# Conditioned mixing, convolution and FFN over nested seven-product matrix multiplications

A Trainium2 kernel in Tile, and a series of changes to it. Each change is traced through the code, then its result is given.

The kernel walks 56 steps `(r, g)`: seven rounds of `ROUNDS`, one per outer product of a seven-product scheme, times eight groups; `P5` covers steps 32 to 39. In each step TensorE forms inner products in the PSUM tiles kept in `banks`, and VectorE or ScalarE adds or copies them into `accs`, which are either `olds` loaded from `part_d` or a fresh tile. For a pair of groups, `multiply_third` and `multiply_more` replace some inner products by quarter products shared by both groups; fresh `P5` results wait in `folds` until `u1` and `u2` are added in a later step. All large tiles share tag `s` with 26 slots, GpSimd forms most of the operand sums, and Tile orders the engines from the recorded reads and writes. Mixing, convolution and a gathered FFN follow in the last round and after it.

## The inputs

The reference program's inputs, by name, type and shape:

~~~text
x: float32 [32, 128, 2048]
cond_128: float32 [32, 128]
fside_S_0: float32 [128]
L0_cond_W0: float32 [128, 128]
L0_cond_b0: float32 [128]
L0_cond_W1: float32 [128, 128]
L0_cond_b1: float32 [128]
L0_cond_W2: float32 [128, 8]
L0_cond_b2: float32 [8]
L0_cond_weight: float32 [8, 128, 128, 1]
L0_cond_bias_k: float32 [8, 128]
L0_ffn_W: float32 [2048, 2048]
L0_ffn_bias: float32 [2048]
L0_ffn_A: float32 [16, 16, 2048]
L0_ffn_Bf: float32 [16, 2048, 16]
L0_ffn_coeffs: float32 [16]
L0_ffn_scales: float32 [16]
L1_cond_weight: float32 [128, 32, 9]
L1_cond_c_weight: float32 [128, 128]
L1_ffn_up: float32 [16, 128, 512]
L1_ffn_down: float32 [16, 512, 128]
L1_ffn_perm: int32 [2048]
~~~

## The kernel

This version passes the check below. Parts that the changes do not touch are left out, as marked.

~~~python
from contextlib import ExitStack
import concourse.bass as bass
import concourse.tile as tile
from concourse import mybir
from concourse.masks import make_identity
from concourse._compat import with_exitstack
FP = mybir.dt.float32
I32 = mybir.dt.int32
AF = mybir.ActivationFunctionType
ALU = mybir.AluOpType
AX = mybir.AxisListType
PSUM = bass.MemoryType.PSUM
DRAM = bass.MemoryType.DRAM
P = 128
B = 32
L = 2048
QW = 512
KEXP = 8
GR = 4
GC = 32
TAPS = 9
NPH = 4
NK = 4
NM = QW // NK
NQ = QW // 2
NCH = L // P
NH = 16
MC = 4
GB = 4
NG = B // GB
GT = GB * P
SLOTS = 26
SMALLS = (
    ("cond", B), ("W0", P), ("b0", 1), ("W1", P), ("b1", 1), ("W2", KEXP), ("b2", KEXP),
    ("bias_k", KEXP), ("cw", GR * P), ("fside", GR),
)
ROUNDS = ("P1", "P2", "P6", "P7", "P5", "P3", "P4")
PAIRS = {
    "P1": (0, 1, 2, 3), "P2": (0, 1, 2, 3), "P6": (0, 1, 2, 3), "P7": (0, 1, 2, 3),
    "P5": (0, 1, 2, 3), "P3": (0, 1, 2, 3), "P4": (0,),
}
MORE = {"P6": (1,), "P7": (1, 2, 3), "P3": (1, 2, 3), "P5": (1,)}
MIXES = {
    "P1": (0, 0, 0, 0, 0, 0, 2, 5),
    "P2": (0, 2, 2, 2, 2, 2, 2, 2),
    "P6": (0, 2, 1, 2, 2, 2, 2, 2),
    "P7": (0, 2, 1, 2, 1, 2, 2, 1),
    "P5": (0, 1, 0, 1, 0, 1, 2, 2),
    "P3": (0, 2, 1, 2, 1, 2, 2, 2),
    "P4": (0,) * 8,
}
ENDS = ("P1", "P4")
EARLY = 2
@with_exitstack
def adaln_ffn_kernel(
    ctx: ExitStack,
    tc: tile.TileContext,
    x: bass.AP,
    xT: bass.AP,
    smalls: bass.AP,
    mixT: bass.AP,
    WT: bass.AP,
    fbias: bass.AP,
    A: bass.AP,
    BfT: bass.AP,
    coeffs: bass.AP,
    toep: bass.AP,
    ffw: bass.AP,
    perm: bass.AP,
    out: bass.AP,
):
    nc = tc.nc
    dram = ctx.enter_context(tc.tile_pool(name="dram", bufs=1, space=DRAM))
    const = ctx.enter_context(tc.tile_pool(name="const", bufs=1))
    agp = ctx.enter_context(tc.tile_pool(name="agp", bufs=2))
    big = ctx.enter_context(tc.tile_pool(name="big", bufs=SLOTS))
    psum = ctx.enter_context(tc.tile_pool(name="psum", bufs=1, space=PSUM))
    banks = [psum.tile([P, QW], FP, name=f"bank{i}", tag=f"bank{i}") for i in range(8)]
    def slot(name, shape=(P, L)):
        return big.tile(list(shape), FP, name=name, tag="s")
    def bank():
        return banks.pop(0)
    def done(*ps):
        banks.extend(ps)
    def halves(t):
        return [t[:, r * NQ : (r + 1) * NQ] for r in range(2)]
    def scratch(name, shape=(P, L)):
        return dram.tile(list(shape), FP, name=name, tag=name)
# ... lines 89 to 104 left out
    mix = const.tile([P, KEXP, P], FP, name="mix", tag="mix")
    att_bc = const.tile([P, B * KEXP], FP, name="att_bc", tag="att_bc")
    aggb = const.tile([P, B], FP, name="aggb", tag="aggb")
    ctxb = const.tile([P, GR, B], FP, name="ctxb", tag="ctxb")
    ctx34 = const.tile([P, GR, B], FP, name="ctx34", tag="ctx34")
    pos = const.tile([P, NH], I32, name="pos", tag="pos")
    row = const.tile([P, NH], I32, name="row", tag="row")
    orow = const.tile([P, NG, NH], I32, name="orow", tag="orow")
    wsc = const.tile([P, 2], FP, name="wsc", tag="wsc")
    cs = const.tile([P, 4], FP, name="cs", tag="cs")
    a_sb = [slot(f"a_sb{h}", (P, 4, 2, 2, P)) for h in range(2)]
    bf_sb = [slot(f"bf_sb{h}", (P, 2, 2, QW)) for h in range(2)]
    def a_load(h, k0, k1):
        nc.sync.dma_start(
            a_sb[h][:, k0:k1].rearrange("p k c t i -> p (k c t i)"),
            A[:, (4 * h + k0) * QW : (4 * h + k1) * QW],
        )
    def a_scale(h, k0, k1):
        for c in range(2):
            cols = a_sb[h][:, k0:k1, c]
            nc.vector.tensor_scalar(cols, cols, wsc[:, c : c + 1], None, ALU.mult)
    def b_load(h, q, o0=0, n=QW, eng=nc.sync):
        eng.dma_start(bf_sb[h][:, q, :, o0 : o0 + n], BfT[:, 2 * h + q, :, o0 : o0 + n])
    def warm_up():
        t = slot("warm", (P, QW))
        nc.vector.memset(t, 0.0)
        pw = bank()
        for n in (QW, QW, NQ):
            nc.tensor.matmul(pw[:, 0:n], lhsT=t[:, 0:P], rhs=t[:, 0:n], start=True, stop=True)
        done(pw)
    wsum = slot("wsum", (P, 2, 2, QW))
    def w_load(kh, oh, kc):
        t = slot(f"w_{kh}{oh}{kc}", (P, 2, 2, QW))
        nc.sync.dma_start(t.rearrange("p k o c -> p (k o c)"), WT[kh, oh, kc])
        return t
    def w_store(k, t, eng=nc.gpsimd):
        eng.dma_start(wb_d[k], t.rearrange("p k o c -> p (k o c)"))
    def w_make(k, t, between=lambda: None):
        kh, oh, kc = k
        for oi in range(2):
            for ki in range(2):
                pw = bank()
                n = QW // 2 if k == (0, 0, 0) and oi == 0 else QW
                for o0 in range(0, QW, n):
                    for c in range(2):
                        nc.tensor.matmul(
                            pw[:, o0 : o0 + n], lhsT=a_sb[kh][:, kc, c, ki],
                            rhs=bf_sb[oh][:, oi, c, o0 : o0 + n], start=(c == 0), stop=(c == 1),
                        )
                nc.vector.tensor_tensor(t[:, ki, oi], pw, t[:, ki, oi], ALU.add)
                done(pw)
                between()
        w_store(k, t)
    def a_combine(kh, tt):
        s = slot(f"sa_{kh}", (P, 4, 4, P))
        x11, x12, x21, x22 = (a_sb[kh][:, :, c, ki] for ki in range(2) for c in range(2))
        tt(s[:, 0], x21, x22, ALU.add)
        tt(s[:, 1], s[:, 0], x11, ALU.subtract)
        tt(s[:, 2], x11, x21, ALU.subtract)
        tt(s[:, 3], x12, s[:, 1], ALU.subtract)
        return {
            "P1": x11, "P2": x12, "P3": s[:, 3], "P4": x22,
            "P5": s[:, 0], "P6": s[:, 1], "P7": s[:, 2],
        }
    def b_combine(oh, tt):
        t = slot(f"tb_{oh}", (P, 4, QW))
        b11, b12, b21, b22 = (bf_sb[oh][:, oi, c] for c in range(2) for oi in range(2))
        parts = [
            (t[:, 0], b12, b11), (t[:, 1], b22, t[:, 0]), (t[:, 2], b22, b12), (t[:, 3], b21, t[:, 1])
        ]
        def part():
            if parts:
                tt(*parts.pop(0), ALU.subtract)
        return part, {
            "P1": b11, "P2": b21, "P3": b22, "P4": t[:, 3],
            "P5": t[:, 0], "P6": t[:, 1], "P7": t[:, 2],
        }
    def w_make_two(ks, ts, sa, tb):
        pxs, pys, pzs = ([bank() for _ in ks] for _ in range(3))
        def product(n, ps, first, last, ki, oi):
            for (_, _, kc), p, t in zip(ks, ps, ts):
                nc.tensor.matmul(
                    p, lhsT=sa[n][:, kc], rhs=tb[n], start=first, stop=last, skip_group_check=True
                )
                nc.vector.tensor_tensor(t[:, ki, oi], p, t[:, ki, oi], ALU.add)
        product("P1", pxs, True, False, 0, 0)
        product("P2", pzs, True, True, 0, 0)
        done(*pzs)
        product("P6", pxs, False, False, 0, 1)
        product("P5", pys, True, False, 1, 1)
        product("P7", pxs, False, False, 1, 1)
        product("P3", pys, False, True, 0, 1)
        done(*pys)
        product("P4", pxs, False, True, 1, 0)
# ... lines 199 to 201 left out
    def row_sums(oh, t):
        for ki in range(2):
            nc.vector.tensor_tensor(wsum[:, oh], wsum[:, oh], t[:, ki], ALU.add)
    def inner_weights(name, ts, between=lambda kc: None):
        t1, t2, t4 = (slot(f"{name}_t{k}", (P, 4, QW)) for k in (1, 2, 4))
        tt = nc.gpsimd.tensor_tensor
        for kc, t in enumerate(ts):
            between(kc)
            b11, b12, b21, b22 = (t[:, ki, oi] for ki in range(2) for oi in range(2))
            tt(t1[:, kc], b12, b11, ALU.subtract)
            tt(t2[:, kc], b22, t1[:, kc], ALU.subtract)
            tt(t4[:, kc], b21, t2[:, kc], ALU.subtract)
        for t in ts:
            tt(t[:, 0, 1], t[:, 1, 1], t[:, 0, 1], ALU.subtract)
        return {
            "t4": t4,
            "P1": [t[:, 0, 0] for t in ts], "P2": [t[:, 1, 0] for t in ts],
            "P3": [t[:, 1, 1] for t in ts], "P7": [t[:, 0, 1] for t in ts],
            "P4": [t4[:, kc] for kc in range(4)], "P5": [t1[:, kc] for kc in range(4)],
            "P6": [t2[:, kc] for kc in range(4)],
        }
    def x_load(g, tp, kh):
        t = slot(f"xt_{g}{tp}{kh}", (P, 2, 2, QW))
        nc.sync.dma_start(t.rearrange("p k s c -> p (k s c)"), xT[g, tp, kh])
        return t
    def part_load(n, g, shape=(P, 2, 2, QW)):
        t = slot(f"{n}_{g}", shape)
        nc.sync.dma_start(t.rearrange("p k s c -> p (k s c)"), part_d[n, g])
        return t
    def part_store(n, g, t, eng=nc.gpsimd):
        eng.dma_start(part_d[n, g], t.rearrange("p k s c -> p (k s c)"))
    def pieces(out, a, b, op):
        for i in range(2):
            for j in range(2):
                nc.gpsimd.tensor_tensor(out[:, i, j], a[:, i, j], b[:, i, j], op)
    def outer_sums(g, ts):
        b, a, c = ts
        pieces(b, b, a, ALU.add)
        if g < EARLY:
            part_store("s1", g, b)
        pieces(a, b, c, ALU.subtract)
        part_store("s2", g, a)
        return a
    def x_loads(r, g):
        if g < EARLY and r in ("P6", "P5"):
            return [part_load("s2" if r == "P6" else "s1", g)]
        return {
            "P1": lambda: [x_load(g, 0, 0)],
            "P2": lambda: [x_load(g, 0, 1)],
            "P6": lambda: [x_load(g, 1, 0), x_load(g, 1, 1), x_load(g, 0, 0)],
            "P7": lambda: [x_load(g, 0, 0), x_load(g, 1, 0)],
            "P5": lambda: [x_load(g, 1, 0), x_load(g, 1, 1)],
            "P4": lambda: [x_load(g, 1, 1)],
            "P3": lambda: [x_load(g, 0, 1), part_load("s2", g)],
        }[r]()
    def x_combine(r, g, ts):
        a = ts[0]
        tt = nc.gpsimd.tensor_tensor
        if r == "P6" and len(ts) > 1:
            a = outer_sums(g, ts)
        if r in ("P7", "P5", "P3") and len(ts) > 1:
            pieces(a, a, ts[1], ALU.add if r == "P5" else ALU.subtract)
        xa[steps.index((r, g))] = a
        s = ss[steps.index((r, g))] = slot(f"s_{r}{g}", (P, 4, QW))
        a11, a12, a21, a22 = a[:, 0, 0], a[:, 1, 0], a[:, 0, 1], a[:, 1, 1]
        tt(s[:, 0], a21, a22, ALU.add)
# ... lines 268 to 270 left out
        return {
            "P1": a11, "P2": a12, "P3": s[:, 3], "P4": a22,
            "P5": s[:, 0], "P6": s[:, 1], "P7": s[:, 2],
        }
    xa, ss = {}, {}
    ADDED = {
        "P1": [(None, "p1")],
        "P2": [("p1", "c00")],
        "P6": [("p1", "u1")],
        "P7": [("u1", "u2")],
        "P5": [("u1", "u3"), ("u2", "c11")],
        "P4": [("u2", "c10")],
        "P3": [("u3", "c01")],
    }
    def multiply(r, g, lhs, rhs, olds, between):
        px, py, pz = bank(), bank(), bank()
        accs = olds if olds[0] is not None else [slot(f"m_{r}{g}", (P, 2, 2, QW))]
        fresh = set()
        def add(si, oi, ps):
            for acc in accs:
                to = acc[:, si, oi]
                if olds[0] is not None or (si, oi) in fresh:
                    nc.vector.tensor_tensor(to, ps, to, ALU.add)
                else:
                    nc.scalar.copy(to, ps)
            fresh.add((si, oi))
        def product(k, ps, first, last):
            for kc in range(4):
                nc.tensor.matmul(
                    ps, lhsT=lhs[k][:, bass.ts(kc, P)], rhs=rhs[k][kc],
                    start=first and kc == 0, stop=last and kc == 3, skip_group_check=True,
                )
# ... lines 303 to 314 left out
        between(3)
        product("P7", px, False, False)
        add(1, 1, px)
        between(4)
        product("P3", py, False, True)
        add(0, 1, py)
        done(py)
# ... lines 322 to 324 left out
        done(px)
        for (_, new), acc in zip(ADDED[r], accs):
            part_store(new, g, acc, nc.sync)
    def third_weights(name, rhs):
        others, quarters = [], []
        for i, k in enumerate(("P2", "P4")):
            t = slot(f"{name}_q{i}", (P, 4, 2, NQ))
            q = {"P1": [], "P2": [], "P3": [], "P4": [], "P5": [], "P6": [], "P7": []}
            for kc in range(2):
                (r11, r12), (r21, r22) = (halves(rhs[k][2 * h + kc]) for h in range(2))
# ... lines 335 to 353 left out
    def in_pair(r, g):
        return g // 2 in PAIRS[r]
    rest = []
    def third_inputs(i, eng, later=False):
# ... lines 358 to 363 left out
        rest.append((t[:, 1], t[:, 0], x11, ALU.subtract))
        if not later:
            sums_rest(eng, 2)
        rest.append((t[:, 2], x11, x21, ALU.subtract))
        rest.append((t[:, 3], x12, t[:, 1], ALU.subtract))
        if eng is nc.gpsimd:
            sums_rest(eng)
        return {
            "P1": x11, "P2": x12, "P3": t[:, 3], "P4": x22,
            "P5": t[:, 0], "P6": t[:, 1], "P7": t[:, 2],
        }
    def sums_rest(eng, n=4):
        for _ in range(min(n, len(rest))):
            eng.tensor_tensor(*rest.pop(0))
    def more_weights(name, rhs):
        quarters, ops = [], []
        for i, k in enumerate(("P3", "P7")):
            t = slot(f"{name}_v{i}", (P, 4, 2, NQ))
            q = {"P1": [], "P2": [], "P3": [], "P4": [], "P5": [], "P6": [], "P7": []}
            for kc in range(2):
                (r11, r12), (r21, r22) = (halves(rhs[k][2 * h + kc]) for h in range(2))
# ... lines 385 to 392 left out
            nc.gpsimd.tensor_tensor(*op, ALU.subtract)
        return quarters, ops[8:]
    def more_inputs(i):
        (x11, x12), (x21, x22) = (
            [ss[n][:, 2:4, h * NQ : (h + 1) * NQ] for h in range(2)] for n in (i, i + 1)
        )
        tt = nc.gpsimd.tensor_tensor
        t = slot(f"sv_{i}", (P, 4, 2, NQ))
        tt(t[:, 0], x21, x22, ALU.add)
        tt(t[:, 1], t[:, 0], x11, ALU.subtract)
        tt(t[:, 2], x11, x21, ALU.subtract)
        tt(t[:, 3], x12, t[:, 1], ALU.subtract)
        return {
            "P1": x11, "P2": x12, "P3": t[:, 3], "P4": x22,
            "P5": t[:, 0], "P6": t[:, 1], "P7": t[:, 2],
        }
    def in_more(r, g):
        return g // 2 in MORE.get(r, ())
    def multiply_more(r, g, lhs, rhs, accs, between, families):
        px, py = bank(), bank()
        fresh = accs[0] is None
        early = not fresh
        if fresh:
            accs = [slot(f"m_{r}{g}", (P, 2, 2, QW))]
        untouched = [(si, oi) for si in range(2) for oi in range(2)] if fresh else []
        if g % 2 == 0:
            both = [accs]
            held.extend((both, {}, {}))
        both, *sums = held
        if g % 2:
            both.append(accs)
        def add(ps, *to):
            for si, oi in to:
                for acc in accs:
                    if (si, oi) in untouched:
                        untouched.remove((si, oi))
                        nc.scalar.copy(acc[:, si, oi], ps)
                    else:
                        nc.vector.tensor_tensor(acc[:, si, oi], ps, acc[:, si, oi], ALU.add)
        def product(k, ps, first, last):
            for kc in range(4):
                nc.tensor.matmul(
                    ps, lhsT=lhs[k][:, bass.ts(kc, P)], rhs=rhs[k][kc],
                    start=first and kc == 0, stop=last and kc == 3, skip_group_check=True,
                )
        def quarter(n, k):
            quarters, x = families[n]
            qs = sums[n]
            if k in ("P1", "P5", "P2"):
                qs[k] = bank()
            ps = qs[{"P6": "P1", "P7": "P1", "P4": "P1", "P3": "P5"}.get(k, k)]
            first, last = k in ("P1", "P2", "P5"), k in ("P2", "P3", "P4")
            for i, out in enumerate(halves(ps)):
                for kc in range(2):
                    nc.tensor.matmul(
                        out, lhsT=x[k][:, 1 - i if n else i, bass.ts(kc, P)],
                        rhs=quarters[i][k][kc],
                        start=first and i == 0 and kc == 0, stop=last and i == 1 and kc == 1,
                        skip_group_check=True,
                    )
            b, h = {
                "P1": (0, 0), "P2": (0, 0), "P6": (0, 1), "P5": (1, 1), "P7": (1, 1),
                "P3": (0, 1), "P4": (1, 0),
            }[k]
            cols = slice(h * NQ, (h + 1) * NQ)
            for acc in both[b]:
                part = acc[:, :, n, cols]
                nc.vector.tensor_tensor(
                    part, ps.rearrange("p (s n) -> p s n", s=2), part, ALU.add
                )
                if n:
                    part = acc[:, 1, 0, cols]
                    nc.vector.tensor_tensor(part, ps[:, NQ : 2 * NQ], part, ALU.add)
            if last:
                done(ps)
        def quarters_of(*nks, now=True):
            if g % 2 and now:
                for n, k in nks:
                    quarter(n, k)
        product("P1", px, True, False)
        add(px, (0, 0))
        between(0)
        quarters_of((0, "P6"), (0, "P5"), now=early)
        if g % 2:
            sums_rest(nc.vector)
        product("P5", py, True, True)
        add(py, (1, 1), (0, 1))
        done(py)
        between(1)
        quarters_of((1, "P6"), (0, "P7"), now=early)
        product("P6", px, False, True)
        add(px, (0, 1), (1, 1), (1, 0))
        done(px)
        between(2)
        if g % 2 == 0:
            quarter(0, "P1")
            quarter(0, "P2")
            between(3)
            quarter(1, "P1")
            between(4)
            quarter(1, "P2")
            between(5)
            return
        quarters_of((0, "P6"), (0, "P5"), (0, "P7"), now=fresh)
        quarters_of((1, "P6"), now=fresh)
        quarters_of((1, "P5"), (0, "P3"))
        between(3)
        quarters_of((1, "P7"), (0, "P4"))
        between(4)
        quarters_of((1, "P3"))
        between(5)
        quarters_of((1, "P4"))
        held.clear()
        if fresh:
            folds.extend((g - 1 + b, accs[0]) for b, accs in enumerate(both))
            return
        for b, accs in enumerate(both):
            for (_, new), acc in zip(ADDED[r], accs):
                part_store(new, g - 1 + b, acc, nc.sync)
    def multiply_third(r, g, lhs, rhs, olds, between, quarters, sq):
        px, py = bank(), bank()
        accs = olds if olds[0] is not None else [slot(f"m_{r}{g}", (P, 2, 2, QW))]
        fresh = set()
        if sq:
            both = [held.pop(), accs]
        def add(si, oi, ps):
            for acc in accs:
                to = acc[:, si, oi]
                if olds[0] is not None or (si, oi) in fresh:
                    nc.vector.tensor_tensor(to, ps, to, ALU.add)
                else:
                    nc.scalar.copy(to, ps)
            fresh.add((si, oi))
        def product(k, ps, first, last):
            for kc in range(4):
                nc.tensor.matmul(
                    ps, lhsT=lhs[k][:, bass.ts(kc, P)], rhs=rhs[k][kc],
                    start=first and kc == 0, stop=last and kc == 3, skip_group_check=True,
                )
        def quarter(k, to):
            if k in ("P1", "P5", "P2"):
                qs[k] = bank()
            ps = qs[{"P6": "P1", "P7": "P1", "P4": "P1", "P3": "P5"}.get(k, k)]
            first, last = k in ("P1", "P2", "P5"), k in ("P2", "P3", "P4")
            for i, out in enumerate(halves(ps)):
                for kc in range(2):
                    nc.tensor.matmul(
                        out, lhsT=sq[k][:, i, bass.ts(kc, P)], rhs=quarters[i][k][kc],
                        start=first and i == 0 and kc == 0, stop=last and i == 1 and kc == 1,
                        skip_group_check=True,
                    )
            b, h = to
            for acc in both[b]:
                part = acc[:, :, 0, h * NQ : (h + 1) * NQ]
                nc.vector.tensor_tensor(
                    part, ps.rearrange("p (s n) -> p s n", s=2), part, ALU.add
                )
            if last:
                done(ps)
        qs = {}
        turns = [
            (("P1", (0, 0)), ("P2", (0, 0))), (("P6", (0, 1)), ("P5", (1, 1))),
            (("P7", (1, 1)), ("P3", (0, 1))), (("P4", (1, 0)),),
        ]
        def turn(n, now):
            if sq and now:
                for k, to in turns[n]:
                    quarter(k, to)
        early = r not in ENDS and olds[0] is not None
        product("P1", px, True, False)
        add(0, 0, px)
        between(0)
        turn(0, early)
        if sq:
            sums_rest(nc.vector)
        product("P5", py, True, False)
        add(1, 1, py)
        between(1)
        turn(1, early)
        product("P6", px, False, False)
        add(0, 1, px)
        between(2)
        turn(2, early)
        product("P3", py, False, True)
        add(0, 1, py)
        done(py)
        between(3)
        turn(3, early)
        product("P7", px, False, True)
        add(1, 1, px)
        add(1, 0, px)
        done(px)
        turn(0, not early)
        between(4)
        turn(1, not early)
        turn(2, not early)
        between(5)
        turn(3, not early)
        if not sq:
            held.append(accs)
            return
        if r == "P5" and olds[0] is None:
            folds.extend((g - 1 + b, accs[0]) for b, accs in enumerate(both))
            return
        for b, accs in enumerate(both):
            for (_, new), acc in zip(ADDED[r], accs):
                part_store(new, g - 1 + b, acc, nc.scalar if (r, g) == ("P1", 5) else nc.sync)
    held, folds = [], []
    def outer_weights(r, kc):
        def get(d):
            t = slot(f"wo_{r}{kc}", (P, 2, 2, QW))
            nc.sync.dma_start(t.rearrange("p k o c -> p (k o c)"), d)
            return t
        def w(kh, oh):
            return wb_d[kh, oh, kc]
        srcs = {
            "P6": [w(1, 1), w(0, 1), w(0, 0)],
            "P7": [w(1, 1), w(0, 1)],
            "P5": [w(0, 1), w(0, 0)],
            "P4": [w(1, 0), t2_d[kc]],
            "P3": [w(1, 1)],
        }[r]
        ts = [get(d) for d in srcs]
        def combine():
            if len(ts) > 1:
                pieces(ts[0], ts[0], ts[1], ALU.subtract)
            if len(ts) > 2:
                pieces(ts[0], ts[0], ts[2], ALU.add)
                nc.gpsimd.dma_start(t2_d[kc], ts[0].rearrange("p k o c -> p (k o c)"))
            return ts[0]
        return combine
    ags = {}
    late, ins, pms, xgs, x1ts, va, vb, hts, open_ = {}, {}, {}, {}, {}, {}, {}, {}, {}
    def mixed_kernel(b, ks):
        if ks[0] == 0:
            ags[b] = agp.tile([P, P], FP, name=f"ags_{b}", tag="ag")
        ag = ags[b]
        for k in ks:
            att = att_bc[:, b * KEXP + k : b * KEXP + k + 1]
            if k == 0:
                nc.vector.tensor_scalar(ag, mix[:, 0], att, None, ALU.mult)
            else:
                nc.vector.scalar_tensor_tensor(ag, mix[:, k], att, ag, ALU.mult, ALU.add)
        if ks[-1] == KEXP - 1:
            nc.scalar.dma_start(ag_d[b // NCH][:, bass.ts(b % NCH, P)], ags.pop(b))
    def mix_loads(b):
        g, tp, s = b // GB, b % GB // 2, b % 2
        ag = agp.tile([P, P], FP, name=f"agl_{b}", tag="ag")
# ... lines 641 to 650 left out
    def mix_bias(b):
        xt = ins[b][1]
        for f in range(NPH):
            nc.gpsimd.tensor_tensor(xt[:, f], xt[:, f], late["fb"][:, f], ALU.add)
    def mix_begin(b):
        pms[b] = [bank() for f in range(NPH)]
        for f, pm in enumerate(pms[b]):
            nc.scalar.mul(pm, late["w1"][:, f], aggb[:, b : b + 1])
    def mix_work(b):
        u, xt, ag = ins.pop(b)
        c, j = divmod(b, 2)
        if j == 0:
            xgs[c] = [slot(f"xg_{c}_{i}", (P, 2, 2, QW)) for i in range(2)]
        for f, pm in enumerate(pms.pop(b)):
            nc.tensor.matmul(
                pm, lhsT=ag, rhs=u[:, f], start=False, stop=True, skip_group_check=True
# ... lines 667 to 673 left out
    def store(c, o, h, t):
        g, j = c // 2, c % 2
        nc.sync.dma_start(
            hx_d[g][:, o, j * 2 * P : (j + 1) * 2 * P].rearrange(
                "(p h s) t -> p h s t", h=2, s=2 * NM // GC
            )[:, h],
            t.rearrange("p k s j r c -> p (k s) (j r c)"),
        )
    def rows_tile(name):
        return slot(name, (P, 2, NM // GC, 2, GR, GC))
    def rows(t, k, i, v):
        for r in range(2):
            nc.vector.transpose(
                t[:, k, :, :, 2 * i + r].rearrange("p s j c -> p j s c"),
                v[:, r].rearrange("p j (s c) -> p j s c", c=GC),
            )
# ... lines 690 to 702 left out
    def conv_inputs(c, i, part):
# ... lines 704 to 709 left out
        if part < 2:
# ... lines 711 to 720 left out
            if part == 0:
# ... lines 722 to 724 left out
                stt(v[2], o1, 2.0, e1, ALU.mult, ALU.add)
            else:
                tt(v[1], e0, o0, ALU.subtract)
                stt(v[3], o1, -2.0, e1, ALU.mult, ALU.add)
        else:
            v0, v5 = (vb[c][:, i, q].rearrange("p (r m) -> p r m", r=4) for q in range(2))
            stt(v0, d[1], -5.0, d[3], ALU.mult, ALU.add)
# ... lines 732 to 735 left out
    def conv_product(ps, k, i, v, first, last):
        for r, (out, rhs) in enumerate(zip(halves(ps), halves(v))):
            w = late["tw"][:, k - 1] if 1 <= k <= 4 else late["te"][:, k // 5]
            nc.tensor.matmul(
                out, lhsT=w[:, 2 * i + r], rhs=rhs,
                start=first and r == 0, stop=last and r == 1, skip_group_check=True,
            )
    def biased(out, ps, c, i, bias, scale):
        for r in range(2):
            for j in range(2):
                part = slice((2 * r + j) * NM, (2 * r + j + 1) * NM)
                b = 2 * c + j
                nc.scalar.activation(
                    out[:, part], ps[:, part], AF.Identity,
                    bias=bias[:, 2 * i + r, b : b + 1], scale=scale,
                )
    def conv_tile(n):
        return late["cv"][:, n]
    def conv_begin(c, i):
        px, py = bank(), bank()
        v = va[c, i]
        conv_product(px, 1, i, v[:, 0], True, False)
        conv_product(py, 3, i, v[:, 2], True, False)
        q, s = conv_tile(0), conv_tile(1)
        biased(q, px, c, i, ctxb, 2.0)
        nc.scalar.mul(s, py, 2.0)
        open_[c, i] = px, py, q, s
    def conv_middle(c, i):
        px, py, q, s = open_[c, i]
        v = va[c, i]
        conv_product(px, 2, i, v[:, 1], False, False)
        conv_product(py, 4, i, v[:, 3], False, True)
        r = conv_tile(2)
        biased(r, py, c, i, ctxb, 2.0)
        nc.vector.tensor_tensor(q, q, px, ALU.subtract)
        nc.vector.tensor_tensor(s, s, py, ALU.subtract)
        nc.vector.tensor_tensor(v[:, 2], px, r, ALU.add)
        done(py)
        open_[c, i] = px, q, s, r
# ... lines 775 to 787 left out
    def conv_rows(c, i):
        if i == 0:
            hts[c] = [rows_tile(f"ht_{c}{h}") for h in range(2)]
        y = va.pop((c, i))
        for k in (1, 2, 3, 0):
            rows(hts[c][k // 2], k % 2, i, y[:, k].rearrange("p (r j m) -> p r j m", r=2, j=2))
        if i == 1:
            for h, t in enumerate(hts.pop(c)):
                store(c, 0, h, t)
    def stage(k, f):
        for c in range(B // 2):
            n = k - (8 * c - 21)
            if -2 <= n <= 9:
                f(c, n)
    def stage_first(c, n):
        if n in (-2, 1):
            mix_loads(2 * c + (n == 1))
        if n in (-1, 2):
            mix_bias(2 * c + (n == 2))
    def stage_second(c, n):
        if n in (6, 9):
            conv_middle(c, int(n == 9))
        if n in (5, 8):
            conv_inputs(c, int(n == 8), 1)
        if n in (0, 2):
            mix_begin(2 * c + n // 2)
    def stage_third(k):
        stage(k, third_products)
        stage(k, third_rest)
    def third_products(c, n):
        if n in (5, 8):
            conv_begin(c, int(n == 8))
        if n in (6, 9):
            conv_end(c, int(n == 9))
        if n in (0, 2):
            mix_work(2 * c + n // 2)
    def third_rest(c, n):
        if n in (6, 9):
            conv_rows(c, int(n == 9))
        if n == 3:
            residual_rows(c, 0, 0)
            residual_rows(c, 0, 1)
        if n in (4, 5, 7, 8):
            conv_inputs(c, int(n > 5), 2 * (n in (5, 8)))
        if n in (4, 5):
            residual_rows(c, 1, n - 4)
        if n == 8:
            xgs.pop(c)
    ws = []
    t_ring, gl_ring = [], []
    def rings():
        for i in range(3):
            t = slot(f"t_{i}", (P, 2, 2, GT))
            t_ring.extend(t[:, j] for j in range(2))
        for i in range(2):
            t = slot(f"gl_{i}", (P, MC, GT))
            gl_ring.extend(t[:, m] for m in range(MC))
    def gather(g, h, t):
        nc.gpsimd.indirect_dma_start(
            out=t.rearrange("p k t -> p (k t)"), out_offset=None,
            in_=hx_d[g].rearrange("l k t -> l (k t)"),
            in_offset=bass.IndirectOffsetOnAxis(ap=row[:, h : h + 1], axis=0),
        )
    def gather_two(k):
        for i in range(2):
            ts[k + i] = t_ring.pop(0)
            gather(*heads[k + i], ts[k + i])
    def ffn_up(g, h, t):
        gl = [gl_ring.pop(0) for m in range(MC)]
        w = ws[h // 2][:, h % 2]
        for m in range(MC):
            pu = bank()
            nc.tensor.matmul(
                pu, lhsT=w[:, m * P : (m + 1) * P], rhs=t[:, 0], start=True, stop=True
            )
            nc.scalar.activation(gl[m], pu, AF.Gelu)
            done(pu)
        return gl
    def ffn_down(g, h, gl, t):
        pd = bank()
        w = ws[h // 2][:, h % 2]
        for m in range(MC):
# ... lines 870 to 872 left out
            )
        gl_ring.extend(gl)
        nc.vector.tensor_tensor(t[:, 1], pd, t[:, 1], ALU.add)
        done(pd)
# ... lines 877 to 881 left out
    def pair(k):
        t = slot(f"ws{k}", (P, 2, 8 * P))
        nc.sync.dma_start(t.rearrange("p h w -> p (h w)"), ffw[k])
        ws.append(t)
    def late_loads():
        late["cv"] = slot("cv", (P, NPH, QW))
        late["tw"] = slot("tw_l", (P, 4, GR, P))
        nc.sync.dma_start(late["tw"].rearrange("p k r c -> p (k r c)"), tw_d)
        late["w1"] = slot("w1", (P, NPH, QW))
        nc.sync.dma_start(late["w1"].rearrange("p f n -> p (f n)"), w1_d.to_broadcast([P, L]))
        late["fb"] = slot("fb", (P, NPH, QW))
        nc.sync.dma_start(
            late["fb"].rearrange("p f n -> p (f n)"), fbias.to_broadcast([P, L])
        )
# ... lines 896 to 898 left out
        def take(rows, cols):
            used[0] += cols
            return sm[0:rows, used[0] - cols : used[0]]
# ... lines 902 to 1028 left out
    ]
    steps = [(r, g) for r in ROUNDS for g in range(NG)]
    warm_up()
    nc.scalar.dma_start(cs, coeffs)
# ... lines 1033 to 1053 left out
    def make_first(kc):
        t = first[kc]
        if kc == 3:
            w_make(blocks[kc], t, part)
        else:
            w_make(blocks[kc], t)
        made.append(blocks[kc])
        if kc == 2:
            lhs[0] = x_combine(*steps[0], xs.pop(0))
        nc.gpsimd.tensor_tensor(wsum[:, 0, 1], wsum[:, 0, 1], t[:, 0, 1], ALU.add)
    rhs = inner_weights("P1", first, make_first)
    a_load(1, 0, 4)
    unsummed, unsummed_first = [], list(first)
    olds = {}
    chain = small()
    nxt, waiting, ts, quarter_ops, more_ops = {}, {}, {}, [], []
    mixes = [(b, k) for b in range(B) for k in range(KEXP)]
    heads = [(g, h) for g in range(NG) for h in range(NH)]
    def olds_load(i):
        r, g = steps[i]
        olds[i] = [None] if r == "P5" and g < 6 else [old and part_load(old, g) for old, _ in ADDED[r]]
    for i, (r, g) in enumerate(steps):
        ri = i // NG
        last_round = ri + 1 == len(ROUNDS)
        if i + 1 < len(steps):
            if i + 1 not in xs:
                xs[i + 1] = x_loads(*steps[i + 1])
            if not last_round:
                lhs[i + 1] = x_combine(*steps[i + 1], xs.pop(i + 1))
                if g == 2 * PAIRS[r][0]:
                    quarters, quarter_ops = third_weights(r, rhs)
                if in_pair(r, g) and g % 2 == 0 and g > 0:
                    if r != "P6":
                        sq = third_inputs(i, nc.gpsimd)
                    elif in_more(r, g):
                        sq = third_inputs(i, nc.vector, True)
                if in_more(r, g) and g % 2 == 0:
                    sv = more_inputs(i)
                if r in MORE and g == 2 * MORE[r][0] - 1:
                    more, more_ops = more_weights(r, rhs)
        if i == 0:
            olds_load(0)
        if i + 1 < len(steps) and not last_round and i != NG - 1:
            olds_load(i + 1)
        fold = folds.pop(0) if folds else None
        if fold:
            fold += ([part_load(old, fold[0]) for old, _ in ADDED["P5"]],)
        ahead = i + 2 < len(steps) and ri > 0 and not last_round
        if ahead and steps[i + 2][0] not in ("P6", "P5"):
            xs[i + 2] = x_loads(*steps[i + 2])
        if g == NG - (1 if ri else 2) and ri < len(ROUNDS) - 1:
            nxt = inner_weights(ROUNDS[ri + 1], [nxt[kc] for kc in range(4)])
        if ri == 0:
            ks = blocks[4 + 2 * g : 6 + 2 * g]
            if ks:
                two = [wt.pop(k) for k in ks]
                w_make_two(ks, two, sa[ks[0][0]], tb[ks[0][1]])
                made.extend(ks)
                if g == 1:
                    a_scale(1, 0, 4)
                    sa[1] = a_combine(1, nc.gpsimd.tensor_tensor)
                if g == 3:
                    part, tb[0] = b_combine(0, nc.gpsimd.tensor_tensor)
                    for _ in range(4):
                        part()
                for k, t in zip(ks, two):
                    unsummed.append((k[1], t))
                    if k[:2] == (1, 0):
                        nxt[k[2]] = t
# ... lines 1123 to 1135 left out
        if last_round:
            stage(k0, stage_first)
        k_early = g if r == "P2" else -1
        if 0 <= k_early < EARLY:
            early_x = [x_load(k_early, *k) for k in ((1, 0), (1, 1), (0, 0))]
        def between(j):
            if j == 3 and 0 <= k_early < EARLY:
                outer_sums(k_early, early_x)
            b = (ri - 1) * (NG - 2) + g + 1 if ri > 0 else g - (NG - 2)
            if j < 4:
                for _ in range(MIXES[r][g]):
                    if mixes:
                        b, k = mixes.pop(0)
                        mixed_kernel(b, (k,))
            if ri == 0 and j == 2:
                for k in blocks[6 + 2 * g : 8 + 2 * g]:
                    wt[k] = w_load(*k)
            if i and j < 4 and quarter_ops:
                nc.vector.tensor_tensor(*quarter_ops.pop(0), ALU.subtract)
            if j < 4 and more_ops:
                nc.vector.tensor_tensor(*more_ops.pop(0), ALU.subtract)
            if fold and j > 1:
                n, si = divmod(j - 2, 2)
                t = fold[2][n]
                nc.vector.tensor_tensor(t[:, si], t[:, si], fold[1][:, si], ALU.add)
                if si:
                    part_store(ADDED["P5"][n][1], fold[0], t, nc.scalar)
            if i == NG - 1 and j == 3:
                olds_load(i + 1)
            if j == 3 and ahead and steps[i + 2][0] in ("P6", "P5"):
                xs[i + 2] = x_loads(*steps[i + 2])
            if ri == 0 and unsummed and (j in (1, 3) and (i, j) != (1, 3) or (i, j) == (3, 2)):
                row_sums(*unsummed.pop())
            if (i, j) in ((2, 5), (3, 0), (3, 4), (4, 0)) and unsummed_first:
                t = unsummed_first.pop(0)
                tt = nc.vector.tensor_tensor
                tt(wsum[:, 0, 0], wsum[:, 0, 0], t[:, 0, 0], ALU.add)
                tt(wsum[:, 0], wsum[:, 0], t[:, 1], ALU.add)
            if last_round:
                if j == 1 and i + 1 < len(steps):
                    lhs[i + 1] = x_combine(*steps[i + 1], xs.pop(i + 1))
                    olds_load(i + 1)
                if j == 4 and i + 2 < len(steps):
                    xs[i + 2] = x_loads(*steps[i + 2])
                if j in (2, 4):
                    stage(k0 + j // 2, stage_first)
                if j % 2:
                    stage_third(k0 + j // 2)
                else:
                    stage(k0 + j // 2, stage_second)
        if in_more(r, g):
            multiply_more(
                r, g, lhs.pop(i), rhs, olds.pop(i), between, ((quarters, sq), (more, sv))
            )
        elif in_pair(r, g):
            multiply_third(
                r, g, lhs.pop(i), rhs, olds.pop(i), between, quarters, sq if g % 2 else None
            )
        else:
            multiply(r, g, lhs.pop(i), rhs, olds.pop(i), between)
        xa.pop(i - 1, None)
        ss.pop(i - 1, None)
        if in_more(r, g) and r == "P6":
            sums_rest(nc.vector, 2)
        elif in_pair(r, g) and g % 2 == 0 and (g == 0 or r == "P6" or last_round):
            sq = third_inputs(i, nc.gpsimd if r in ENDS else nc.vector)
        next(chain, None)
        if i > 4:
# ... lines 1204 to 1209 left out
        if g == NG - 1 and ri + 1 < len(ROUNDS):
            rhs = nxt
            nxt = {}
    assert not mixes
    before = None
    for k, (g, h) in enumerate(heads):
        if k % 2 == 0 and k + 2 < len(heads):
            gather_two(k + 2)
# ... lines 1218 to 1222 left out
        stage(k, stage_second)
        if before is not None:
            ffn_down(*before)
        stage_third(k)
        before = (g, h, gl, t)
    ffn_down(*before)
def kernel(**inputs):
# ... lines 1230 to 1243 left out
    A = a["L0_ffn_A"].reshape(2, P, 2, 2, 4, P)
    BfT = a["L0_ffn_Bf"].transpose(0, 2, 1).reshape(2, P, L)
    WT = a["L0_ffn_W"].T[:, order].reshape(2, 2, 4, P, 2, 2, QW)
# ... lines 1247 to 1250 left out
    smalls = {
# ... lines 1252 to 1257 left out
        "b2": np.tile(a["L0_cond_b2"], (P, 1)),
        "bias_k": a["L0_cond_bias_k"].T[chan],
        "cw": np.tile(cw1, (1, 1, NPH, 1)),
        "fside": np.tile(a["fside_S_0"].reshape(GR, GC).T, (NPH, 1)),
# ... lines 1262 to 1280 left out
    for name, v in laid.items():
        v = np.ascontiguousarray(v)
        arrays[f"in_{name}"] = v
        args.append(
            nc.dram_tensor(f"in_{name}", v.shape, mybir.dt.from_np(v.dtype), kind="ExternalInput").ap()
        )
    args.append(nc.dram_tensor("out_0", (NG * L, GT), FP, kind="ExternalOutput").ap())
# ... lines 1288 to 1293 left out
~~~

## The check

Each version is built for the chip and then run in the instruction-level simulator with its race detector on. The run must end, and the outputs must be finite and agree with the reference within bounds. A version can fail by a data race (a PSUM bank conflict among them), a semaphore race, a deadlock, NaN or inf, wrong values, a read of memory that it has not written, or a refusal by the build. The simulator fills memory that was never written with NaN and refuses most reads of bytes that still belong to an earlier tile. Tile gives a tile its slot at its first write; tiles of one tag take their slots in the order in which the code first writes them, while other ready work may be reordered; a deadlock over slots is found when the kernel is built.

## Change 1, to the kernel above

~~~diff
--- before.py
+++ after.py
@@ -39,7 +39,7 @@
     "P1": (0, 1, 2, 3), "P2": (0, 1, 2, 3), "P6": (0, 1, 2, 3), "P7": (0, 1, 2, 3),
     "P5": (0, 1, 2, 3), "P3": (0, 1, 2, 3), "P4": (0,),
 }
-MORE = {"P6": (1,), "P7": (1, 2, 3), "P3": (1, 2, 3), "P5": (1,)}
+MORE = {"P6": (1,), "P7": (1, 2, 3), "P3": (1, 2, 3)}
 MIXES = {
     "P1": (0, 0, 0, 0, 0, 0, 2, 5),
     "P2": (0, 2, 2, 2, 2, 2, 2, 2),
@@ -558,7 +558,7 @@
             if sq and now:
                 for k, to in turns[n]:
                     quarter(k, to)
-        early = r not in ENDS and olds[0] is not None
+        early = r not in ENDS and r != "P5"
         product("P1", px, True, False)
         add(0, 0, px)
         between(0)
@@ -1071,7 +1071,7 @@
     heads = [(g, h) for g in range(NG) for h in range(NH)]
     def olds_load(i):
         r, g = steps[i]
-        olds[i] = [None] if r == "P5" and g < 6 else [old and part_load(old, g) for old, _ in ADDED[r]]
+        olds[i] = [None] if r == "P5" and g < 2 else [old and part_load(old, g) for old, _ in ADDED[r]]
     for i, (r, g) in enumerate(steps):
         ri = i // NG
         last_round = ri + 1 == len(ROUNDS)
@@ -1099,7 +1099,7 @@
         if fold:
             fold += ([part_load(old, fold[0]) for old, _ in ADDED["P5"]],)
         ahead = i + 2 < len(steps) and ri > 0 and not last_round
-        if ahead and steps[i + 2][0] not in ("P6", "P5"):
+        if ahead and steps[i + 2][0] != "P6":
             xs[i + 2] = x_loads(*steps[i + 2])
         if g == NG - (1 if ri else 2) and ri < len(ROUNDS) - 1:
             nxt = inner_weights(ROUNDS[ri + 1], [nxt[kc] for kc in range(4)])
@@ -1162,7 +1162,7 @@
                     part_store(ADDED["P5"][n][1], fold[0], t, nc.scalar)
             if i == NG - 1 and j == 3:
                 olds_load(i + 1)
-            if j == 3 and ahead and steps[i + 2][0] in ("P6", "P5"):
+            if j == 3 and ahead and steps[i + 2][0] == "P6":
                 xs[i + 2] = x_loads(*steps[i + 2])
             if ri == 0 and unsummed and (j in (1, 3) and (i, j) != (1, 3) or (i, j) == (3, 2)):
                 row_sums(*unsummed.pop())
~~~

The change takes `P5` out of `MORE`, loads `P5`'s `olds` from group 2 on, runs its quarter products after `P7`'s, and issues its x loads at the step's start. Two things are to be checked: whether every tile of tag `s` can get one of the 26 slots in the code's first-write order, and whether `multiply_third` adds every quarter product to its group's `accs` before `part_store`.

`rhs` holds 7 slots, `quarters` 2 and the `P3` weights at most 4, one per `kc`: 13. When step 33 first writes `m_P51`, three x tiles, two `s_` tiles, `sq`, `m_P50`, two `olds` and two x tiles loaded ahead make at most 24, so it is at most the 25th. From group 2 on `accs` are `olds` loaded a step earlier, and the products ask for no slot. If step 35's fold waits for `u1` at `between(2)`, `product("P3", py, False, True)` and `product("P7", px, False, True)` need no later add and free that step's `s_` tile; `u1` is stored at `between(3)`, before `u2` is used at `between(4)`. In step 39, 26 tiles precede `P3`'s `t1`, `t2` and `t4`, which take slots that step's products free.

`early` is False for `P5`, so all four turns follow `add(1, 0, px)`. They hold seven quarters, each added `for acc in both[b]`, and the `part_store` loop comes after them. Pair 0 has `olds` None and goes to `folds`; steps 34 and 35 add `u1` and `u2` once.

Verdict: it passes the check.

Result: the version passed the check.

## Change 2, on top of change 1

~~~diff
--- before.py
+++ after.py
@@ -558,7 +558,7 @@
             if sq and now:
                 for k, to in turns[n]:
                     quarter(k, to)
-        early = r not in ENDS and r != "P5"
+        early = r not in ENDS and olds[0] is not None
         product("P1", px, True, False)
         add(0, 0, px)
         between(0)
@@ -591,7 +591,7 @@
         if not sq:
             held.append(accs)
             return
-        if r == "P5" and olds[0] is None:
+        if r == "P5":
             folds.extend((g - 1 + b, accs[0]) for b, accs in enumerate(both))
             return
         for b, accs in enumerate(both):
~~~

The change lets `multiply_third` run `P5`'s quarter products early where `olds` are loaded, and sends every `P5` pair's results to `folds` instead of `part_store`. Two things are to be checked: whether each `accs[0]` put in `folds` holds only `P5`'s own product, so that `u1` and `u2` are added once, and whether every slot of tag `s` is released before a later first write needs it.

For group 2 `olds_load` loads two tiles, `u1` and `u2`, and `multiply_third` takes them as `accs`. Since `olds[0] is not None`, `add` runs `nc.vector.tensor_tensor(to, ps, to, ALU.add)` on both, and the quarters add to both. At the end `accs[0]` is therefore `u1` plus the product, not the product alone.

`if r == "P5":` now sends `(g - 1 + b, accs[0])` to `folds`. The later step loads `u1` and `u2` again with `part_load(old, fold[0])`, both unchanged in `part_d`, and adds `fold[1]` to each. So `u3` becomes 2·`u1` plus the product, and `c11` becomes `u1` + `u2` plus the product. `accs[1]`, which held the right `c11`, is never stored. Only groups 0 and 1, which start fresh, come out right.

As for slots, from group 2 on the adds ask for none, and a fold's `u1` is stored at `between(3)`, before `between(4)` touches its `u2`. Six groups of eight carry finite, wrong sums, and `P3` passes `u3` on into `c01`.

Verdict: it gives wrong values.

Result: the version gave wrong values.

~~~text
output 0 (32, 128, 2048): relative error 4.318e-01 (under 2e-2 is asked for); farthest at (10, 109, 816): -22316.517578125 for -10322.384765625
~~~

## Change 3, on top of change 1

~~~diff
--- before.py
+++ after.py
@@ -45,8 +45,8 @@
     "P2": (0, 2, 2, 2, 2, 2, 2, 2),
     "P6": (0, 2, 1, 2, 2, 2, 2, 2),
     "P7": (0, 2, 1, 2, 1, 2, 2, 1),
-    "P5": (0, 1, 0, 1, 0, 1, 2, 2),
-    "P3": (0, 2, 1, 2, 1, 2, 2, 2),
+    "P5": (0, 0, 0, 1, 1, 2, 2, 2),
+    "P3": (0, 2, 1, 2, 1, 2, 2, 1),
     "P4": (0,) * 8,
 }
 ENDS = ("P1", "P4")
@@ -1071,7 +1071,7 @@
     heads = [(g, h) for g in range(NG) for h in range(NH)]
     def olds_load(i):
         r, g = steps[i]
-        olds[i] = [None] if r == "P5" and g < 2 else [old and part_load(old, g) for old, _ in ADDED[r]]
+        olds[i] = [None] if r == "P5" else [old and part_load(old, g) for old, _ in ADDED[r]]
     for i, (r, g) in enumerate(steps):
         ri = i // NG
         last_round = ri + 1 == len(ROUNDS)
~~~

The change starts every `P5` group from a fresh accumulator that is folded in later, and moves some mixed-kernel steps between `P5` and `P3` in `MIXES`. Two things are to be checked: whether the folds of groups 6 and 7 store `u3` and `c11` before any load of them, and whether the fold tiles kept into `P3` leave enough slots of tag `s`.

`folds` gives up one entry per step: groups 0 to 5 in steps 34 to 39, groups 6 and 7 in steps 40 and 41. There `between(3)` stores `u3` and `between(5)` stores `c11`, while `olds_load` fetches `u3` of groups 6 and 7 in steps 45 and 46. The first place holds.

In step 39 these precede `inner_weights("P3", ...)`: `rhs` 7, `quarters` 2, `P3` weights 4, three x tiles, two `s_` tiles, `sq`, `m_P56`, `m_P55` with its `u1` and `u2`, `u3` of group 0, and two tiles loaded for step 41. That is 26. `product("P5", py, True, False)` frees `P5`'s `t1`, which `P3`'s `t1` takes; `P3`'s `t2` finds all 26 held.

`product("P6", px, False, False)` waits for the copy of `px` into fresh `m_P57`, first written after `t2` and `t4`. So `P5`'s tiles, `sq` and `m_P56` stay. The fold in `between(3)` stands behind `add(0, 1, py)` into `m_P57` in the written order that `tc.manual_schedule()` keeps on VectorE, so `m_P55`, `u1`, `u2` stay. The rest belongs to `P3`; the circle is closed.

Verdict: it deadlocks.

Result: the version deadlocked.

~~~text
DeadlockException: Deadlock detected!
Tile P3_t2_3771 (needed by I-3774, InstTensorTensor from kernel.py::212) is waiting for a slot of tag 's' of pool 'big' (bufs=26); all of that tag's slots are held by P3_t1_3770, P5_q0_3253, P5_q1_3258, P5_t2_3150, P5_t4_3151, m_P55_3608, m_P56_3708, s2_1_3768, s_P30_3755, s_P57_3690, sq_38_3695, u1_5_3762, u2_5_3764, u3_0_3760, wo_P30_3400, wo_P31_3452, wo_P32_3549, wo_P33_3606, wo_P50_2718, wo_P51_2790, wo_P52_2908, wo_P53_2976, xt_001_3704, xt_101_3766, xt_610_3545, xt_710_3602.
If the tiles on a line above must be live at the same time, raise bufs= for their tag or give some of them another tag.
  line 1288, in kernel: with tile.TileContext(nc) as tc:
~~~

## Change 4, on top of change 1

~~~diff
--- before.py
+++ after.py
@@ -39,14 +39,14 @@
     "P1": (0, 1, 2, 3), "P2": (0, 1, 2, 3), "P6": (0, 1, 2, 3), "P7": (0, 1, 2, 3),
     "P5": (0, 1, 2, 3), "P3": (0, 1, 2, 3), "P4": (0,),
 }
-MORE = {"P6": (1,), "P7": (1, 2, 3), "P3": (1, 2, 3)}
+MORE = {"P6": (1,), "P7": (1, 2, 3), "P3": (1, 2, 3), "P5": (1,)}
 MIXES = {
     "P1": (0, 0, 0, 0, 0, 0, 2, 5),
     "P2": (0, 2, 2, 2, 2, 2, 2, 2),
     "P6": (0, 2, 1, 2, 2, 2, 2, 2),
     "P7": (0, 2, 1, 2, 1, 2, 2, 1),
-    "P5": (0, 1, 0, 1, 0, 1, 2, 2),
-    "P3": (0, 2, 1, 2, 1, 2, 2, 2),
+    "P5": (0, 0, 0, 1, 1, 2, 2, 2),
+    "P3": (0, 2, 1, 2, 1, 2, 2, 1),
     "P4": (0,) * 8,
 }
 ENDS = ("P1", "P4")
@@ -410,11 +410,6 @@
         return g // 2 in MORE.get(r, ())
     def multiply_more(r, g, lhs, rhs, accs, between, families):
         px, py = bank(), bank()
-        fresh = accs[0] is None
-        early = not fresh
-        if fresh:
-            accs = [slot(f"m_{r}{g}", (P, 2, 2, QW))]
-        untouched = [(si, oi) for si in range(2) for oi in range(2)] if fresh else []
         if g % 2 == 0:
             both = [accs]
             held.extend((both, {}, {}))
@@ -424,11 +419,7 @@
         def add(ps, *to):
             for si, oi in to:
                 for acc in accs:
-                    if (si, oi) in untouched:
-                        untouched.remove((si, oi))
-                        nc.scalar.copy(acc[:, si, oi], ps)
-                    else:
-                        nc.vector.tensor_tensor(acc[:, si, oi], ps, acc[:, si, oi], ALU.add)
+                    nc.vector.tensor_tensor(acc[:, si, oi], ps, acc[:, si, oi], ALU.add)
         def product(k, ps, first, last):
             for kc in range(4):
                 nc.tensor.matmul(
@@ -465,21 +456,21 @@
                     nc.vector.tensor_tensor(part, ps[:, NQ : 2 * NQ], part, ALU.add)
             if last:
                 done(ps)
-        def quarters_of(*nks, now=True):
-            if g % 2 and now:
+        def quarters_of(*nks):
+            if g % 2:
                 for n, k in nks:
                     quarter(n, k)
         product("P1", px, True, False)
         add(px, (0, 0))
         between(0)
-        quarters_of((0, "P6"), (0, "P5"), now=early)
+        quarters_of((0, "P6"), (0, "P5"))
         if g % 2:
             sums_rest(nc.vector)
         product("P5", py, True, True)
         add(py, (1, 1), (0, 1))
         done(py)
         between(1)
-        quarters_of((1, "P6"), (0, "P7"), now=early)
+        quarters_of((1, "P6"), (0, "P7"))
         product("P6", px, False, True)
         add(px, (0, 1), (1, 1), (1, 0))
         done(px)
@@ -493,8 +484,6 @@
             quarter(1, "P2")
             between(5)
             return
-        quarters_of((0, "P6"), (0, "P5"), (0, "P7"), now=fresh)
-        quarters_of((1, "P6"), now=fresh)
         quarters_of((1, "P5"), (0, "P3"))
         between(3)
         quarters_of((1, "P7"), (0, "P4"))
@@ -503,9 +492,6 @@
         between(5)
         quarters_of((1, "P4"))
         held.clear()
-        if fresh:
-            folds.extend((g - 1 + b, accs[0]) for b, accs in enumerate(both))
-            return
         for b, accs in enumerate(both):
             for (_, new), acc in zip(ADDED[r], accs):
                 part_store(new, g - 1 + b, acc, nc.sync)
@@ -558,7 +544,7 @@
             if sq and now:
                 for k, to in turns[n]:
                     quarter(k, to)
-        early = r not in ENDS and r != "P5"
+        early = r not in ENDS
         product("P1", px, True, False)
         add(0, 0, px)
         between(0)
@@ -591,13 +577,10 @@
         if not sq:
             held.append(accs)
             return
-        if r == "P5" and olds[0] is None:
-            folds.extend((g - 1 + b, accs[0]) for b, accs in enumerate(both))
-            return
         for b, accs in enumerate(both):
             for (_, new), acc in zip(ADDED[r], accs):
                 part_store(new, g - 1 + b, acc, nc.scalar if (r, g) == ("P1", 5) else nc.sync)
-    held, folds = [], []
+    held = []
     def outer_weights(r, kc):
         def get(d):
             t = slot(f"wo_{r}{kc}", (P, 2, 2, QW))
@@ -1071,7 +1054,7 @@
     heads = [(g, h) for g in range(NG) for h in range(NH)]
     def olds_load(i):
         r, g = steps[i]
-        olds[i] = [None] if r == "P5" and g < 2 else [old and part_load(old, g) for old, _ in ADDED[r]]
+        olds[i] = [old and part_load(old, g) for old, _ in ADDED[r]]
     for i, (r, g) in enumerate(steps):
         ri = i // NG
         last_round = ri + 1 == len(ROUNDS)
@@ -1095,9 +1078,6 @@
             olds_load(0)
         if i + 1 < len(steps) and not last_round and i != NG - 1:
             olds_load(i + 1)
-        fold = folds.pop(0) if folds else None
-        if fold:
-            fold += ([part_load(old, fold[0]) for old, _ in ADDED["P5"]],)
         ahead = i + 2 < len(steps) and ri > 0 and not last_round
         if ahead and steps[i + 2][0] != "P6":
             xs[i + 2] = x_loads(*steps[i + 2])
@@ -1154,12 +1134,6 @@
                 nc.vector.tensor_tensor(*quarter_ops.pop(0), ALU.subtract)
             if j < 4 and more_ops:
                 nc.vector.tensor_tensor(*more_ops.pop(0), ALU.subtract)
-            if fold and j > 1:
-                n, si = divmod(j - 2, 2)
-                t = fold[2][n]
-                nc.vector.tensor_tensor(t[:, si], t[:, si], fold[1][:, si], ALU.add)
-                if si:
-                    part_store(ADDED["P5"][n][1], fold[0], t, nc.scalar)
             if i == NG - 1 and j == 3:
                 olds_load(i + 1)
             if j == 3 and ahead and steps[i + 2][0] == "P6":
~~~

The change removes `folds` and the fresh path of `multiply_more`, loads `olds` for every `P5` group, returns `P5` group pair 1 to `MORE`, and shifts `MIXES`. Two things are to be checked: whether `multiply_more` and the early turns of `multiply_third` only ever receive loaded `accs`, and whether the two `olds` tiles of each `P5` group fit the 26 slots of tag `s` without a cyclic wait.

`olds_load` now yields None only where `ADDED` names None, which is `"P1": [(None, "p1")]`. `MORE` has the keys `P6`, `P7`, `P3` and `P5`, whose olds are `p1`, `u1`, `u3`, and `u1` with `u2`. `early = r not in ENDS` leaves out `P1`, so the one fresh round keeps its turns after `add(1, 0, px)`. Step 33's turns are now early, as step 9's in `P2` already are, with `quarter_ops` given up in the same way. Outside `P1`, every unconditional VectorE add into `accs` reads a loaded tile.

With loaded `accs`, no product of `P5` first-writes a tile of tag `s`. Step 34 needs its own `sq` and `sv`: `rhs` 7, `quarters` 2, `more` 2, `P3` weights at most 4, two x tiles, two `s_` tiles and two `olds` make at most 21, so they are at most the 22nd and 23rd. In step 39, 13 weight and quarter tiles, three x tiles, two `s_` tiles, `sq`, four `olds`, `u3` of group 0 and two tiles for step 41 make 26. `P3`'s `t1`, `t2` and `t4` then wait only for tiles that step 39's products release, and those wait for no slot. The `MIXES` rows still sum to 256 kernels, so `assert not mixes` holds.

Verdict: it passes the check.

Result: the version passed the check.

## Change 5, on top of change 1

~~~diff
--- before.py
+++ after.py
@@ -591,7 +591,7 @@
         if not sq:
             held.append(accs)
             return
-        if r == "P5" and olds[0] is None:
+        if r == "P5":
             folds.extend((g - 1 + b, accs[0]) for b, accs in enumerate(both))
             return
         for b, accs in enumerate(both):
@@ -1071,7 +1071,7 @@
     heads = [(g, h) for g in range(NG) for h in range(NH)]
     def olds_load(i):
         r, g = steps[i]
-        olds[i] = [None] if r == "P5" and g < 2 else [old and part_load(old, g) for old, _ in ADDED[r]]
+        olds[i] = [None] if r == "P5" else [old and part_load(old, g) for old, _ in ADDED[r]]
     for i, (r, g) in enumerate(steps):
         ri = i // NG
         last_round = ri + 1 == len(ROUNDS)
~~~

The change starts every `P5` group from a fresh accumulator and sends every pair's result to `folds`. Two things are to be checked: whether the folds left after `P5`'s last group store `u3` and `c11` before any load of them, and whether the accumulators waiting in `folds`, with their `u1` and `u2` loads, leave slots of tag `s` for the tiles of `P3`.

After step 39 two entries are left in `folds`, groups 6 and 7, popped in steps 40 and 41. `between(3)` of those steps stores `u3` and `between(5)` stores `c11`; the loads of `u3` for groups 6 and 7 come in steps 45 and 46. Every accumulator is fresh, so each entry holds the product alone. That place holds.

Step 39 reaches `inner_weights("P3", ...)` with four `P5` weight tiles, `P5`'s `t1`, `t2`, `t4`, two `quarters`, four `P3` weight tiles, `xa[38]` to `xa[40]`, two `s_` tiles, `sq`, `m_P56`, the fold's `m_P55`, `u1` and `u2`, `u3` of group 0 and step 41's two loads: 26. `P3`'s `t1` gets the slot of `P5`'s `t1` once `product("P5", py, True, False)` has read it. Nothing is left for `t2`.

The next product, `P6` into `px`, needs `px` copied to `m_P57`, whose first write comes after `t2` and `t4`. The fold's later adds follow `add(0, 1, py)` into `m_P57` in the written order that `tc.manual_schedule()` keeps on VectorE. GpSimd, which would consume step 41's loads, stands at `t2`. From there no slot is released.

Verdict: it deadlocks.

Result: the version deadlocked.

~~~text
DeadlockException: Deadlock detected!
Tile P3_t2_3766 (needed by I-3769, InstTensorTensor from kernel.py::212) is waiting for a slot of tag 's' of pool 'big' (bufs=26); all of that tag's slots are held by P3_t1_3765, P5_q0_3253, P5_q1_3258, P5_t2_3150, P5_t4_3151, m_P55_3608, m_P56_3703, s2_1_3763, s_P30_3750, s_P57_3685, sq_38_3690, u1_5_3757, u2_5_3759, u3_0_3755, wo_P30_3405, wo_P31_3457, wo_P32_3554, wo_P33_3606, wo_P50_2718, wo_P51_2790, wo_P52_2908, wo_P53_2976, xt_001_3699, xt_101_3761, xt_610_3550, xt_710_3602.
If the tiles on a line above must be live at the same time, raise bufs= for their tag or give some of them another tag.
  line 1288, in kernel: with tile.TileContext(nc) as tc:
~~~

## Change 6, on top of change 4

~~~diff
--- before.py
+++ after.py
@@ -39,14 +39,14 @@
     "P1": (0, 1, 2, 3), "P2": (0, 1, 2, 3), "P6": (0, 1, 2, 3), "P7": (0, 1, 2, 3),
     "P5": (0, 1, 2, 3), "P3": (0, 1, 2, 3), "P4": (0,),
 }
-MORE = {"P6": (1,), "P7": (1, 2, 3), "P3": (1, 2, 3), "P5": (1,)}
+MORE = {"P6": (1,), "P7": (1, 2, 3), "P3": (1, 2, 3)}
 MIXES = {
     "P1": (0, 0, 0, 0, 0, 0, 2, 5),
     "P2": (0, 2, 2, 2, 2, 2, 2, 2),
     "P6": (0, 2, 1, 2, 2, 2, 2, 2),
     "P7": (0, 2, 1, 2, 1, 2, 2, 1),
-    "P5": (0, 0, 0, 1, 1, 2, 2, 2),
-    "P3": (0, 2, 1, 2, 1, 2, 2, 1),
+    "P5": (0, 1, 0, 1, 0, 1, 2, 2),
+    "P3": (0, 2, 1, 2, 1, 2, 2, 2),
     "P4": (0,) * 8,
 }
 ENDS = ("P1", "P4")
@@ -410,6 +410,11 @@
         return g // 2 in MORE.get(r, ())
     def multiply_more(r, g, lhs, rhs, accs, between, families):
         px, py = bank(), bank()
+        fresh = accs[0] is None
+        early = not fresh
+        if fresh:
+            accs = [slot(f"m_{r}{g}", (P, 2, 2, QW))]
+        untouched = [(si, oi) for si in range(2) for oi in range(2)] if fresh else []
         if g % 2 == 0:
             both = [accs]
             held.extend((both, {}, {}))
~~~

The change takes `P5` out of `MORE`, restores earlier `MIXES` rows, and puts back the lines in `multiply_more` that set `fresh`, `early`, `accs` and `untouched`. Two things are to be checked: whether `accs[0]` is never None in `multiply_more`, whose `add` does not use `untouched`, and whether all `P5` groups' `olds` and x tiles get slots of tag `s` without a cyclic wait.

`MORE` now names `P6`, `P7` and `P3`, whose `olds` are the loaded `p1`, `u1` and `u3`; only `ADDED["P1"]` has None, and `P1` is not in `MORE`. So in `multiply_more` `fresh` is False, `slot(f"m_{r}{g}", (P, 2, 2, QW))` is not called and `untouched` is empty. `add` always runs the VectorE add, on a tile that a load has filled.

All `P5` groups go through `multiply_third` with two loaded `accs`, so their products first-write no tile of tag `s`. In an odd step the tiles are `rhs` 7, `quarters` 2, `P3` weights at most 4, three x tiles, two `s_` tiles, `sq` and six `olds`: 25. With the next two x tiles there may be 27; the last one waits for this step's products, which release the `s_` tile and need no slot. In step 39 `olds` are four, with `u3` of group 0 and two tiles for step 41: 26. `P3`'s `t1`, `t2` and `t4` follow as the products release `P5`'s tiles. The restored `MIXES` rows again sum to 256, as `assert not mixes` asks.

Verdict: it passes the check.

Result: the version passed the check.

## Change 7, to the kernel above

~~~diff
--- before.py
+++ after.py
@@ -503,9 +503,6 @@
         between(5)
         quarters_of((1, "P4"))
         held.clear()
-        if fresh:
-            folds.extend((g - 1 + b, accs[0]) for b, accs in enumerate(both))
-            return
         for b, accs in enumerate(both):
             for (_, new), acc in zip(ADDED[r], accs):
                 part_store(new, g - 1 + b, acc, nc.sync)
@@ -558,7 +555,7 @@
             if sq and now:
                 for k, to in turns[n]:
                     quarter(k, to)
-        early = r not in ENDS and olds[0] is not None
+        early = r not in ENDS
         product("P1", px, True, False)
         add(0, 0, px)
         between(0)
~~~

The change drops the fold exit from `multiply_more`, so that fresh accumulators reach `part_store`, and lets `multiply_third` run early turns for fresh accumulators too. Two things are to be checked: whether every part of `both[1]` that an early `quarter` reads has already been written, and whether `u3` and `c11` of groups 2 and 3 are both stored with `u1` and `u2` included.

Step 33 is `P5` group 1: `olds[0]` is None, so `accs` is the fresh `m_P51` and `both` is `[held.pop(), accs]`, with `m_P50` complete from step 32. `early` is now True. Before `turn(1)`, `m_P51` has received only `add(0, 0, px)` and `add(1, 1, py)`. `turn(0)` touches `m_P50` alone. In `turn(1)`, `quarter("P5", (1, 1))` takes `part = acc[:, :, 0, h * NQ : (h + 1) * NQ]` of `both[1]`, that is (0, 0) and (1, 0), and the VectorE add reads both.

Part (1, 0) is first written by `add(1, 0, px)`, after `product("P7", px, False, True)`. So the add reads bytes of `m_P51` that still belong to the slot's earlier tile, and the read is refused. A chip would go wrong too: (1, 0) is not in `fresh`, so the later `nc.scalar.copy(to, ps)` overwrites the quarter's sum.

The other place is also broken. Groups 2 and 3 reach `zip(ADDED[r], accs)` with one tile each, storing `u3` without `u1` and no `c11`. That happens at the end of step 35, two steps after the refused read.

Verdict: it reads memory that it has not written, or goes out of bounds.

Result: the version read memory that it had not written, or went out of bounds.

~~~text
RuntimeError: Attempt to read data for sbuf tensor m_P51_3320 (id: 279) accessed memory that's potentially conflicting with
  - wo_P73_2274 (line 80, id: 192)
~~~

## Change 8, on top of change 4

~~~diff
--- before.py
+++ after.py
@@ -39,7 +39,7 @@
     "P1": (0, 1, 2, 3), "P2": (0, 1, 2, 3), "P6": (0, 1, 2, 3), "P7": (0, 1, 2, 3),
     "P5": (0, 1, 2, 3), "P3": (0, 1, 2, 3), "P4": (0,),
 }
-MORE = {"P6": (1,), "P7": (1, 2, 3), "P3": (1, 2, 3), "P5": (1,)}
+MORE = {"P6": (1,), "P7": (1, 2, 3), "P3": (1, 2, 3)}
 MIXES = {
     "P1": (0, 0, 0, 0, 0, 0, 2, 5),
     "P2": (0, 2, 2, 2, 2, 2, 2, 2),
@@ -580,7 +580,7 @@
         for b, accs in enumerate(both):
             for (_, new), acc in zip(ADDED[r], accs):
                 part_store(new, g - 1 + b, acc, nc.scalar if (r, g) == ("P1", 5) else nc.sync)
-    held = []
+    held, folds = [], []
     def outer_weights(r, kc):
         def get(d):
             t = slot(f"wo_{r}{kc}", (P, 2, 2, QW))
@@ -1054,7 +1054,7 @@
     heads = [(g, h) for g in range(NG) for h in range(NH)]
     def olds_load(i):
         r, g = steps[i]
-        olds[i] = [old and part_load(old, g) for old, _ in ADDED[r]]
+        olds[i] = [None] if r == "P5" and g < 6 else [old and part_load(old, g) for old, _ in ADDED[r]]
     for i, (r, g) in enumerate(steps):
         ri = i // NG
         last_round = ri + 1 == len(ROUNDS)
~~~

The change takes `P5` out of `MORE`, defines `folds` again, and starts `P5` groups below 6 from fresh accumulators in `multiply_third`. Two things are to be checked: whether `u1` and `u2` of those groups still reach stored `u3` and `c11`, and whether an early `quarter` adds only to parts of a fresh accumulator that are already written.

For groups 0 to 5 `accs` is one fresh tile, and in the version it starts from `multiply_third` ends in `zip(ADDED[r], accs)` for every round. One tile means one pair: `u3` is stored without `u1`, and `c11` is not stored. `folds = []` does not help, since the exit that filled it and the loop lines that emptied it are gone from that version. This fault first shows at the end of step 33, after the last turn.

`early = r not in ENDS` is True for `P5`, so step 33 runs its turns between the main products. By `turn(1)`, `m_P51` holds (0, 0) from `px` and (1, 1) from `py`. `quarter("P5", (1, 1))` has `b` = 1 and adds to `acc[:, :, 0, h * NQ : (h + 1) * NQ]` in place, which spans (0, 0) and (1, 0). Part (1, 0) waits for `add(1, 0, px)` after `product("P7", px, False, True)`. VectorE thus reads bytes of `m_P51` not yet written, still the slot's earlier tile, before any store of the pair. On a chip the later copy into (1, 0) would also wipe out the quarter.

Verdict: it reads memory that it has not written, or goes out of bounds.

Result: the version read memory that it had not written, or went out of bounds.

~~~text
RuntimeError: Attempt to read data for sbuf tensor m_P51_3314 (id: 279) accessed memory that's potentially conflicting with
  - sv_30_3079 (line 80, id: 259)
~~~

## Change 9, to the kernel above

~~~diff
--- before.py
+++ after.py
@@ -591,9 +591,6 @@
         if not sq:
             held.append(accs)
             return
-        if r == "P5" and olds[0] is None:
-            folds.extend((g - 1 + b, accs[0]) for b, accs in enumerate(both))
-            return
         for b, accs in enumerate(both):
             for (_, new), acc in zip(ADDED[r], accs):
                 part_store(new, g - 1 + b, acc, nc.scalar if (r, g) == ("P1", 5) else nc.sync)
~~~

The change removes the fold exit from `multiply_third`, so that fresh `P5` accumulators go on to the `part_store` loop. Two things are to be checked: whether `zip(ADDED[r], accs)` stores both `u3` and `c11` for groups 0, 1, 4 and 5, and whether what is stored for those groups includes the earlier sums `u1` and `u2`.

`ADDED["P5"]` has two pairs, `("u1", "u3")` and `("u2", "c11")`. For groups 0, 1, 4 and 5 `olds[0]` is None, so `accs` is `[slot(f"m_{r}{g}", (P, 2, 2, QW))]`, one tile, and `both` holds two such lists. `zip(ADDED[r], accs)` stops at the shorter: one `part_store` per group, under the name `u3`. The other store of `c11`, `part_store(ADDED["P5"][n][1], fold[0], t, nc.scalar)` with `n` = 1, runs only for entries of `folds`, and these four groups no longer enter it; only groups 2 and 3 do, from `multiply_more`.

So `c11` of group 0 in `part_d` is never written. It is one of the four result quarters, beside `c00`, `c10` and `c01`, and the simulator fills unwritten memory with NaN: all of it is NaN when it is read.

The second place fails too. The `u3` that is stored is the bare `P5` product, without `u1`, and `P3` builds `c01` on it. That error is finite and would show only when outputs are compared, so the NaN in `c11` is met first.

Verdict: it produces NaN or inf.

Result: the version produced NaN or inf.

~~~text
NonfiniteError: c11_d0_183 has 131072 nan elements, 100%
~~~
